# A change to a kernel

A Trainium2 kernel in raw Bass for eight cores. Each change is traced through the code before it is run; then its result is given, and at the end why.

## The inputs

From the reference program:

~~~python
kernel_name = 'mk_macaron_d1_jaxref_1024_4806f2'
def setup_inputs(seed: int = 0):
    np.random.seed(seed)
    _w = jnp.asarray
    def _L0_attn_setup():
        import jax, jax.numpy as jnp
        import numpy as np
        DIM = 1024
        NUM_HEADS = 16
        HEAD_DIM = DIM // NUM_HEADS
        EPS = 1e-06
        def _xavier(key, shape, gain=0.1):
            fan_in, fan_out = (shape[1], shape[0])
            limit = gain * np.sqrt(6.0 / (fan_in + fan_out))
            return jax.random.uniform(key, shape, jnp.float32, -limit, limit)
        def _phi(x):
            return jax.nn.elu(x) + 1.0
        key = jax.random.key(seed)
        kx, kq, kk, kv, ko = jax.random.split(key, 5)
        B, N = (4, 4096)
        return {'x': jax.random.normal(kx, (B, N, DIM), jnp.float32), 'Wq': _xavier(kq, (DIM, DIM)), 'bq': jnp.zeros((DIM,), jnp.float32), 'Wk': _xavier(kk, (DIM, DIM)), 'bk': jnp.zeros((DIM,), jnp.float32), 'Wv': _xavier(kv, (DIM, DIM)), 'bv': jnp.zeros((DIM,), jnp.float32), 'Wo': _xavier(ko, (DIM, DIM)), 'bo': jnp.zeros((DIM,), jnp.float32)}
    _L0_attn_in = _L0_attn_setup()
    def _L0_ffn_setup():
        import jax, jax.numpy as jnp
        import numpy as np
        key = jax.random.key(seed)
        kx, kw = jax.random.split(key)
        x = jax.random.normal(kx, (32, 4096, 1024), dtype=jnp.float32)
        weight = jax.random.normal(kw, (1024, 1024), dtype=jnp.float32) * 0.01
        return {'x': x, 'weight': weight}
    _L0_ffn_in = _L0_ffn_setup()
    _d = {
        "L0_attn_x": _L0_attn_in["x"],
        "L0_attn_Wq": _L0_attn_in["Wq"],
        "L0_attn_bq": _L0_attn_in["bq"],
        "L0_attn_Wk": _L0_attn_in["Wk"],
        "L0_attn_bk": _L0_attn_in["bk"],
        "L0_attn_Wv": _L0_attn_in["Wv"],
        "L0_attn_bv": _L0_attn_in["bv"],
        "L0_attn_Wo": _L0_attn_in["Wo"],
        "L0_attn_bo": _L0_attn_in["bo"],
        "L0_ffn_weight": _L0_ffn_in["weight"],
    }
    _x0 = _d["L0_attn_x"]
    _d["L0_attn_x"] = jax.random.normal(jax.random.fold_in(jax.random.key(seed), 1), (32, 2048, 1024), dtype=_x0.dtype)
    del _x0
    return _d
~~~

## The kernel

This version passes the check below.

~~~python
import numpy as np
from contextlib import ExitStack
import concourse.bass as bass
import concourse.mybir as mybir
from concourse.bass_utils import run_bass_kernel_spmd
F32 = mybir.dt.float32
BF16 = mybir.dt.bfloat16
AF = mybir.ActivationFunctionType
ALU = mybir.AluOpType
NCORE = 8
SEQ_PER_CORE = 4
SEQ_LEN = 2048
D = 1024
P = 128
NJ = SEQ_LEN // P
NT = SEQ_PER_CORE * NJ
HD = 64
LN_EPS = 1e-5
ATT_EPS = 1e-6
NX = 4
NY = 3
NXY = NX + NY
NA = 6
LF = 2
LX = LF + 1
LQ = 2
LN = NJ + 1
LA = LN + 4
LO = LA + 2
YALL = NT - 19
NEND = NT + LQ - LN
NS = 8
HEADS = ((0, 2), (3, 1))
def xbuf(t):
    return t if t < NS else (t - NS) % NX
def xuse(t):
    return 1 if t < NS else (t - NS) // NX + 1 + (xbuf(t) < NS)
def ybuf(t):
    return NX + t % NY if t < YALL else (t - YALL) % NXY
def yuse(t):
    return sum(ybuf(j) == ybuf(t) for j in range(t + 1))
def upto(n):
    return min(max(n, 0), NT)
def build_nc():
    nc = bass.Bass("TRN2", target_bir_lowering=False)
    x = nc.dram_tensor("x", [SEQ_PER_CORE, SEQ_LEN, D], F32, kind="ExternalInput").ap()
    wqT = nc.dram_tensor("wqT", [D, D], F32, kind="ExternalInput").ap()
    wkT = nc.dram_tensor("wkT", [D, D], F32, kind="ExternalInput").ap()
    wvT = nc.dram_tensor("wvT", [D, D], F32, kind="ExternalInput").ap()
    woT = nc.dram_tensor("woT", [D, D], F32, kind="ExternalInput").ap()
    wfT = nc.dram_tensor("wfT", [D, D], F32, kind="ExternalInput").ap()
    bqc = nc.dram_tensor("bqc", [P, 8], F32, kind="ExternalInput").ap()
    bk = nc.dram_tensor("bk", [1, D], F32, kind="ExternalInput").ap()
    bvh = nc.dram_tensor("bvh", [2, D // 2], F32, kind="ExternalInput").ap()
    bo = nc.dram_tensor("bo", [1, D], F32, kind="ExternalInput").ap()
    out = nc.dram_tensor("out", [SEQ_PER_CORE, SEQ_LEN, D], F32, kind="ExternalOutput").ap()
    y1scr = nc.dram_tensor("y1scr", [NT, P, D], F32, kind="Internal").ap()
    def tok(ap3, t):
        return ap3[t // NJ, (t % NJ) * P:(t % NJ + 1) * P, :]
    es = ExitStack()
    with es:
        sb = lambda name, shape, dt: es.enter_context(nc.sbuf_tensor(name, shape, dt))
        sem = lambda name: es.enter_context(nc.semaphore(name))
        sw = sb("sw", [P, 8, D], BF16)
        wk = sb("wk", [P, 8, D], BF16)
        wv = sb("wv", [P, 8, D], BF16)
        wq = sb("wq", [P, 8, D], BF16)
        wo = sb("wo", [P, 8, D], BF16)
        xy = sb("xy", [P, NXY, D], F32)
        u0 = sb("u0", [P, D], BF16)
        u0fm = sb("u0fm", [P, 8, P], BF16)
        u1 = sb("u1", [P, D], BF16)
        u1fm = sb("u1fm", [P, 2, 4, 8, P], BF16)
        kb = sb("kb", [P, D], BF16)
        ek = sb("ek", [P, D], BF16)
        vb = sb("vb", [P, 2 * 8, 66], BF16)
        att = sb("att", [P, NA, 8, 512], BF16)
        stg = att[:, 0:4, :, :].rearrange("p g a b -> p (g a b)").bitcast(F32).rearrange("p (s n) -> p s n", n=D)
        flat2 = lambda ap: ap.rearrange("p a b -> p (a b)")
        x7 = flat2(att[:, 3, 0:4, :]).bitcast(F32)
        xb = lambda t: x7 if t == NXY else xy[:, xbuf(t), :]
        phk = lambda z: flat2(att[:, 4 + z // 4, 2 * (z % 4):2 * (z % 4) + 2, :]) if z < NS else ek[:, :]
        u1b = lambda f: flat2(att[:, 2, 2 * (f % 4):2 * (f % 4) + 2, :]) if f < NS else u1[:, :]
        rd = sb("rd", [P, 2, 512], F32)
        bz = rd[:, 0, :].rearrange("p (c e) -> p c e", e=HD)
        u2 = sb("u2", [P, D], BF16)
        u2fm = sb("u2fm", [P, 2, 8, P], BF16)
        u0b = lambda a: ek[:, :] if a < NS and a % 2 else u0[:, :]
        u0f = lambda f: u2fm[:, f % 2, :, :] if f < NS else u0fm[:, :, :]
        kbb = lambda i: u2[:, :] if i < NS and i % 2 else kb[:, :]
        ident = sb("ident", [P, P], BF16)
        kvz = sb("kvz", [P, 8, HD], BF16)
        zrep = sb("zrep", [P, 8, HD], BF16)
        bk1 = sb("bk1", [P, D], F32)
        bvb = sb("bvb", [P, 8, HD], F32)
        bob = sb("bob", [P, D], F32)
        bqs = sb("bqs", [P, 8], F32)
        bq1 = sb("bq1", [P, 8], F32)
        epsc = sb("epsc", [P, 1], F32)
        epsa = sb("epsa", [P, 1], F32)
        neg1 = sb("neg1", [P, 1], F32)
        st = sb("st", [P, 3, 2, 6], F32)
        mv1 = sb("mv1", [P, NS, 2], F32)
        mv2 = sb("mv2", [P, 2, 2], F32)
        mv3 = sb("mv3", [P, 2, 2], F32)
        ln1 = sb("ln1", [P, NS, 1], F32)
        ln2 = sb("ln2", [P, 2, 1], F32)
        ln3 = sb("ln3", [P, 2, 1], F32)
        rs1 = sb("rs1", [P, NS, 1], F32)
        nm1 = sb("nm1", [P, NS, 1], F32)
        rs2 = sb("rs2", [P, 2, 1], F32)
        rs3 = sb("rs3", [P, 2, 1], F32)
        nm3 = sb("nm3", [P, 2, 1], F32)
        pA = es.enter_context(nc.psum_tensor("pA", [P, 2, 512], F32))
        pB = es.enter_context(nc.psum_tensor("pB", [P, 2, 512], F32))
        pC = es.enter_context(nc.psum_tensor("pC", [P, 2, 512], F32))
        pKV = es.enter_context(nc.psum_tensor("pKV", [P, 2, 512], F32))
        pKv = pKV[:, :, 0:264].rearrange("p b (c e) -> p b c e", e=66)
        pT = pKV[:, :, :].bitcast(BF16).rearrange("p b (c n) -> p b c n", n=P)
        fps = lambda f: pB if f < NS and f % 2 else pA
        kps = lambda i: pC if i < NS and i % 2 == 0 else pB
        flat = lambda ps: ps[:, :, :].rearrange("p b n -> p (b n)")
        gMem, gBk, gBq, gBias = sem("gMem"), sem("gBk"), sem("gBq"), sem("gBias")
        gWq, gWk, gWv, gWo = sem("gWq"), sem("gWk"), sem("gWv"), sem("gWo")
        gStg = [sem(f"gStg{b}") for b in range(8)]
        sSw = sem("sSw")
        vNm1, sU0, sT0, sT1, tT0, tT1 = [sem(n) for n in ("vNm1", "sU0", "sT0", "sT1", "tT0", "tT1")]
        dX = [sem(f"dX{b}") for b in range(NS)]
        dU0T = sem("dU0T")
        dU1T = [sem(f"dU1T{b}") for b in range(8)]
        dU2T = [sem(f"dU2T{b}") for b in range(2)]
        dY1s = [sem(f"dY1s{b}") for b in range(NS)]
        dY1o = [sem(f"dY1o{b}") for b in range(NX)]
        dY1i = [sem(f"dY1i{b}") for b in range(NXY)]
        dOut = [sem(f"dOut{b}") for b in range(NXY)]
        vC, vBk, vMv1, vU0, vY1, vMv2, vU1 = [sem(n) for n in ("vC", "vBk", "vMv1", "vU0", "vY1", "vMv2", "vU1")]
        vBz, vKvz, vKb, vPhiK, vQ, vAt = [sem(n) for n in ("vBz", "vKvz", "vKb", "vPhiK", "vQ", "vAt")]
        vYb, vY2, vMv3, vNm, vY3 = [sem(n) for n in ("vYb", "vY2", "vMv3", "vNm", "vY3")]
        sC, sR1, sR2, sR3, sEK, sV, sEQ, sLd, sRd, sU2 = [
            sem(n) for n in ("sC", "sR1", "sR2", "sR3", "sEK", "sV", "sEQ", "sLd", "sRd", "sU2")]
        tF, tKV, tK, tV, tN, tQ, tA, tF2 = [sem(n) for n in ("tF", "tKV", "tK", "tV", "tN", "tQ", "tA", "tF2")]
        block = es.enter_context(nc.Block())
        SLOTS = range(NT + LO)
        def spilled(e, j):
            if j < NS:
                e.wait_ge(dY1s[j], 16)
            else:
                e.wait_ge(dY1o[xbuf(j)], 16 * ((j - NS) // NX + 1))
        @block.sync
        def _(e):
            def load_x(a):
                e.dma_start(out=xb(a), in_=tok(x, a)).then_inc(dX[xbuf(a)], 16)
            load_x(0)
            for c in range(8):
                e.dma_start(out=stg[:, c, :], in_=wfT[c * P:(c + 1) * P, :]).then_inc(gStg[c], 16)
                if c % 2:
                    if c < 7:
                        load_x((c + 1) // 2)
            for a in range(4, NS):
                if a == 7:
                    e.wait_ge(sSw, 8)
                load_x(a)
            e.wait_ge(gWv, 16)
            for f in range(NS):
                e.wait_ge(vY1, f + 1)
                e.dma_start(out=y1scr[f], in_=xb(f)).then_inc(dY1s[f], 16)
            for i in SLOTS:
                f = i + LF
                if NS <= f < NT:
                    e.wait_ge(vU1, f + 1)
                    e.wait_ge(tQ, 8 * (f // 4 - 1))
                    e.dma_start(out=u1fm[:, (f // 4) % 2, f % 4, :, :], in_=u1[:, :],
                                transpose=True).then_inc(dU1T[f % 8], 16)
                a = i + LX
                if NS <= a < NT:
                    e.wait_ge(vU0, a - NS + 1)
                    e.wait_ge(tF, a)
                    e.dma_start(out=u0fm[:, :, :], in_=u0[:, :], transpose=True).then_inc(dU0T, 16)
                if NS <= a + 2 < NT:
                    j = a + 2 - NX if a + 2 >= NS + NX else a + 2 - NS
                    e.wait_ge(vU1, j + 1)
                    spilled(e, j)
                    load_x(a + 2)
                o = i - LO
                if 0 <= o < NT:
                    e.wait_ge(vY3, o + 1)
                    e.dma_start(out=tok(out, o), in_=xy[:, ybuf(o), :]).then_inc(dOut[ybuf(o)], 16)
                t = i - LA
                if 0 <= t < NT:
                    e.wait_ge(sU2, t + 1)
                    if t >= 2:
                        e.wait_ge(tF2, t - 1)
                    e.dma_start(out=u2fm[:, t % 2, :, :], in_=u2[:, :],
                                transpose=True).then_inc(dU2T[t % 2], 16)
            e.wait_ge(vY3, NT)
            for b in range(NXY):
                e.wait_ge(dOut[b], 16 * sum(ybuf(t) == b for t in range(NT)))
        @block.gpsimd
        def _(e):
            e.memset(epsc[:, :], LN_EPS).then_inc(gMem, 1)
            e.memset(epsa[:, :], ATT_EPS).then_inc(gMem, 1)
            e.memset(neg1[:, :], -1.0).then_inc(gMem, 1)
            e.memset(vb[:, :, HD:66], 1.0).then_inc(gMem, 1)
            e.memset(ident[:, :], 1.0).then_inc(gMem, 1)
            e.wait_ge(gMem, 5)
            e.affine_select(out=ident[:, :], in_=ident[:, :], pattern=[[-1, P]], compare_op=ALU.is_equal,
                            fill=0.0, base=0, channel_multiplier=1).then_inc(gMem, 1)
            e.wait_ge(sSw, 6)
            e.dma_start(out=wk[:, :, :], in_=wkT.rearrange("(c p) d -> p c d", p=P)).then_inc(gWk, 16)
            e.dma_start(out=bk1[:, :], in_=bk[0:1, :].broadcast_to([P, D])).then_inc(gBk, 16)
            e.dma_start(out=wv[:, :, :], in_=wvT.rearrange("(c p) d -> p c d", p=P)).then_inc(gWv, 16)
            e.dma_start(out=bqs[:, :], in_=bqc[:, :]).then_inc(gBq, 16)
            e.dma_start(out=wq[:, :, :], in_=wqT.rearrange("(c p) d -> p c d", p=P)).then_inc(gWq, 16)
            for i in SLOTS:
                if i == 6:
                    e.dma_start(out=bvb[0:64, :, :].rearrange("p c e -> p (c e)"),
                                in_=bvh[0:1, :].broadcast_to([64, D // 2])).then_inc(gBias, 16)
                    e.dma_start(out=bvb[64:128, :, :].rearrange("p c e -> p (c e)"),
                                in_=bvh[1:2, :].broadcast_to([64, D // 2])).then_inc(gBias, 16)
                    e.dma_start(out=bob[:, :], in_=bo[0:1, :].broadcast_to([P, D])).then_inc(gBias, 16)
                f = i + LF
                if NS <= f < NT:
                    e.wait_ge(vY1, f + 1)
                    e.dma_start(out=y1scr[f], in_=xb(f)).then_inc(dY1o[xbuf(f)], 16)
                if 8 <= i < 16:
                    c = i - 8
                    for half, head in enumerate(HEADS[c % 2]):
                        head = 4 * (c // 2) + head
                        e.dma_start(out=wo[half * HD:(half + 1) * HD, c, :],
                                    in_=woT[head * HD:(head + 1) * HD, :]).then_inc(gWo, 16)
                t = i - LA + 1
                if 0 <= t < NT:
                    b = ybuf(t)
                    if yuse(t) >= 2:
                        e.wait_ge(dOut[b], 16 * (yuse(t) - 1))
                    else:
                        spilled(e, max(j for j in range(NT) if xbuf(j) == b))
                    spilled(e, t)
                    e.dma_start(out=xy[:, b, :], in_=y1scr[t]).then_inc(dY1i[b], 16)
        vn = [0]
        def vsync(v, ins):
            vn[0] += 1
            ins.then_inc(vC, 1)
            v.wait_ge(vC, vn[0])
        def bn_two(v, s, src):
            v.bn_stats(st[:, s, 0, :], src[:, 0:512])
            vsync(v, v.bn_stats(st[:, s, 1, :], src[:, 512:1024]))
        def aggr(v, s, mv):
            return v.bn_aggr(mv, st[:, s, :, :].rearrange("p a b -> p (a b)"))
        def phi_q(v, q, k):
            c = 2 * (q % 4) + k
            dst = att[:, (q // 4) % NA, c, :]
            v.wait_ge(sEQ, 2 * q + k + 1)
            vsync(v, v.tensor_scalar(dst, dst, 1.0, None, ALU.min))
            v.scalar_tensor_tensor(dst, pA[:, k, :], bq1[:, c:c + 1], dst, ALU.add, ALU.max).then_inc(vQ, 1)
        def phi_k(v, i):
            v.wait_ge(sEK, i + 1)
            vsync(v, v.tensor_scalar(phk(i), phk(i), 1.0, None, ALU.min))
            v.tensor_tensor(phk(i), phk(i), kbb(i), ALU.max).then_inc(vPhiK, 1)
        def mult_attn(v, n, k):
            num = (pB, pC)[k] if n < NEND else (pA, pKV)[k]
            v.wait_ge(sRd, 2 * n + k + 1)
            v.tensor_tensor(att[:, (n // 4) % NA, 2 * (n % 4) + k, :], num[:, 1, :], rd[:, k, :],
                            ALU.mult).then_inc(vAt, 1)
        def kv_state(v, s):
            v.wait_ge(tKV, NJ * (s + 1))
            if s == 0:
                v.wait_ge(gBias, 48)
            if s >= 1:
                v.wait_ge(tN, 2 * NJ * s)
                v.wait_ge(vAt, 2 * NJ * s)
            for b in range(2):
                c4 = slice(4 * b, 4 * b + 4)
                zb = pKv[:, b, :, HD:HD + 1].broadcast_to([P, 4, HD])
                v.tensor_tensor(bz[:, c4, :], bvb[:, c4, :], zb, ALU.mult).then_inc(vBz, 1)
                v.tensor_copy(zrep[:, c4, :], zb)
                v.wait_ge(vBz, 2 * s + b + 1)
                kv = v.tensor_tensor(kvz[:, c4, :], pKv[:, b, :, 0:HD], bz[:, c4, :], ALU.add)
            kv.then_inc(vKvz, 1)
        @block.vector
        def _(v):
            def norm0(a):
                v.wait_ge(sR1, a + 1)
                if a == NS:
                    v.wait_ge(tT0, NS)
                else:
                    v.wait_ge(dU0T, 16 * (a - NS))
                v.tensor_scalar(u0[:, :], xb(a), mv1[:, a % NS, 0:1], rs1[:, a % NS, :],
                                ALU.subtract, ALU.mult).then_inc(vU0, 1)
            def stats0(a):
                v.wait_ge(dX[xbuf(a)], 16 * xuse(a))
                bn_two(v, 0, xb(a))
                if a >= NS:
                    v.wait_ge(sR1, a - NS + 1)
                aggr(v, 0, mv1[:, a % NS, :]).then_inc(vMv1, 1)
            def neg_mean0(a):
                v.wait_ge(vMv1, a + 1)
                v.tensor_scalar(nm1[:, a, :], mv1[:, a, 0:1], -1.0, None, ALU.mult).then_inc(vNm1, 1)
            def stats1(f):
                v.wait_ge(vY1, f + 1)
                bn_two(v, 1, xb(f))
                if f >= 2:
                    v.wait_ge(sR2, f - 1)
                aggr(v, 1, mv2[:, f % 2, :]).then_inc(vMv2, 1)
            def resid1(f):
                v.wait_ge(tF, f + 1)
                v.scalar_tensor_tensor(xb(f), flat(fps(f)), 0.5, xb(f), ALU.mult, ALU.add).then_inc(vY1, 1)
            def norm1(f):
                v.wait_ge(sR2, f + 1)
                v.tensor_scalar(u1b(f), xb(f), mv2[:, f % 2, 0:1], rs2[:, f % 2, :],
                                ALU.subtract, ALU.mult).then_inc(vU1, 1)
            def k_half(i, h):
                v.wait_ge(tK, 2 * i + h + 1)
                if h == 0 and i >= 2:
                    v.wait_ge(vPhiK, i - 1 if i < NS else i)
                v.tensor_tensor(kbb(i)[:, h * 512:(h + 1) * 512], kps(i)[:, h, :],
                                bk1[:, h * 512:(h + 1) * 512], ALU.add).then_inc(vKb, 1)
            for a in range(4):
                stats0(a)
                neg_mean0(a)
            for f in range(NS):
                resid1(f)
                if f == 0:
                    v.wait_ge(sSw, 8)
                stats1(f)
                if f + 4 < NS:
                    stats0(f + 4)
                    neg_mean0(f + 4)
                if f >= 4:
                    v.wait_ge(tT1, f - 3)
                norm1(f)
            v.wait_ge(gBk, 16)
            v.tensor_scalar(bk1[:, :], bk1[:, :], 1.0, None, ALU.add).then_inc(vBk, 1)
            v.wait_ge(vBk, 1)
            for i in range(NS):
                if i == 1:
                    v.wait_ge(sU0, NS)
                for h in range(2):
                    k_half(i, h)
                if i >= 1:
                    phi_k(v, i - 1)
            phi_k(v, NS - 1)
            for i in SLOTS:
                a, f, n, q, z, t, o = i + LX, i + LF, i - LN, i - LQ, i - 1, i - LA, i - LO
                hasF, hasN, hasQ = 0 <= f < NT, 0 <= n < NT, 0 <= q < NT
                last = 0 <= z < NT and z % NJ == NJ - 1
                hasF = hasF and f >= NS
                if NS <= a < NT:
                    stats0(a)
                if hasN and hasF:
                    v.wait_ge(tN, 2 * n + 2)
                    mult_attn(v, n, 0)
                if hasF:
                    resid1(f)
                if hasN and hasF:
                    mult_attn(v, n, 1)
                if last and hasF:
                    kv_state(v, z // NJ)
                if hasF:
                    stats1(f)
                if NS <= i < NT:
                    k_half(i, 0)
                if hasF:
                    if f > NS:
                        v.wait_ge(dU1T[(f - 1) % 8], 16 * ((f - 1) // 8))
                    norm1(f)
                if NS <= i < NT:
                    k_half(i, 1)
                if NS <= a < NT:
                    norm0(a)
                if NS <= i < NT:
                    phi_k(v, i)
                if hasQ:
                    if q == 0:
                        v.wait_ge(gBq, 16)
                        vsync(v, v.tensor_scalar(bq1[:, :], bqs[:, :], 1.0, None, ALU.add))
                    phi_q(v, q, 0)
                if hasN and hasQ and not hasF:
                    v.wait_ge(tN, 2 * n + 2)
                    mult_attn(v, n, 0)
                    mult_attn(v, n, 1)
                if last and not hasF:
                    kv_state(v, z // NJ)
                if hasQ:
                    phi_q(v, q, 1)
                if 0 <= t < NT:
                    yb = xy[:, ybuf(t), :]
                    v.wait_ge(dY1i[ybuf(t)], 16 * yuse(t))
                    v.tensor_tensor(yb, yb, bob[:, :], ALU.add).then_inc(vYb, 1)
                    v.wait_ge(tA, t + 1)
                    v.wait_ge(vYb, t + 1)
                    v.tensor_tensor(yb, flat(pB), yb, ALU.add).then_inc(vY2, 1)
                if hasN and not hasQ:
                    v.wait_ge(tN, 2 * n + 2)
                    mult_attn(v, n, 0)
                    mult_attn(v, n, 1)
                if 0 <= t < NT:
                    v.wait_ge(vY2, t + 1)
                    bn_two(v, 2, yb)
                    if t >= 2:
                        v.wait_ge(sU2, t - 1)
                    aggr(v, 2, mv3[:, t % 2, :]).then_inc(vMv3, 1)
                    v.wait_ge(vMv3, t + 1)
                    v.tensor_scalar(nm3[:, t % 2, :], mv3[:, t % 2, 0:1], -1.0, None, ALU.mult).then_inc(vNm, 1)
                if 0 <= o < NT:
                    v.wait_ge(tF2, o + 1)
                    yb = xy[:, ybuf(o), :]
                    v.scalar_tensor_tensor(yb, flat(pC), 0.5, yb, ALU.mult, ALU.add).then_inc(vY3, 1)
        sn = [0]
        def rstd(e, var, tmp, dst, done):
            sn[0] += 1
            e.activation(tmp, var, AF.Ln, bias=epsc[:, :]).then_inc(sC, 1)
            e.wait_ge(sC, sn[0])
            e.activation(dst, tmp, AF.Exp, scale=-0.5).then_inc(done, 1)
        def rden(e, den, dst, k):
            e.activation(dst, den, AF.Ln, bias=epsa[:, :]).then_inc(sLd, 1)
            e.wait_ge(sLd, k)
            e.activation(dst, dst, AF.Exp, scale=-1.0).then_inc(sRd, 1)
        @block.scalar
        def _(e):
            def rstd1(a):
                e.wait_ge(vMv1, a + 1)
                if a >= 2 * NS:
                    e.wait_ge(vU0, a - 2 * NS + 1)
                rstd(e, mv1[:, a % NS, 1:2], ln1[:, a % NS, :], rs1[:, a % NS, :], sR1)
            def rstd2(f):
                e.wait_ge(vMv2, f + 1)
                if f >= 2:
                    e.wait_ge(vU1, f - 1)
                rstd(e, mv2[:, f % 2, 1:2], ln2[:, f % 2, :], rs2[:, f % 2, :], sR2)
            def norm0(a):
                rstd1(a)
                e.wait_ge(sR1, a + 1)
                e.wait_ge(vNm1, a + 1)
                sn[0] += 1
                e.activation(nm1[:, a, :], nm1[:, a, :], AF.Identity, scale=rs1[:, a, :]).then_inc(sC, 1)
                e.wait_ge(sC, sn[0])
                if a >= 2:
                    e.wait_ge(tT0, a - 1)
                e.activation(u0b(a), xb(a), AF.Identity, bias=nm1[:, a, :], scale=rs1[:, a, :]).then_inc(sU0, 1)
            def evict0(a):
                e.wait_ge(tT0, a + 1)
                if a >= 2:
                    e.wait_ge(tF, a - 1)
                e.copy(u0f(a), pT[:, 0, :, :]).then_inc(sT0, 1)
            def evict1(f):
                e.wait_ge(tT1, f + 1)
                e.copy(u1fm[:, f // 4, f % 4, :, :], pT[:, 1, :, :]).then_inc(sT1, 1)
            def sign(c):
                e.wait_ge(gStg[c], 16)
                e.sign(sw[:, c, :], stg[:, c, :]).then_inc(sSw, 1)
            def exp_k(i):
                e.wait_ge(vKb, 2 * i + 2)
                e.activation(phk(i), kbb(i), AF.Exp, bias=neg1[:, :]).then_inc(sEK, 1)
            def rdens(n):
                x_, y_ = (pB, pC) if n < NEND else (pA, pKV)
                e.wait_ge(tN, 2 * n + 1)
                if n >= 1:
                    e.wait_ge(vAt, 2 * n)
                rden(e, x_[:, 0, :], rd[:, 0, :], 2 * n + 1)
                rden(e, y_[:, 0, :], rd[:, 1, :], 2 * n + 2)
            e.wait_ge(gMem, 6)
            norm0(0)
            for c in range(0, 2):
                sign(c)
            evict0(0)
            norm0(1)
            for c in range(2, 4):
                sign(c)
            evict0(1)
            norm0(2)
            for c in range(4, 6):
                sign(c)
            norm0(3)
            for c in range(6, 8):
                sign(c)
            for f in range(NS):
                if f + 2 < NS:
                    evict0(f + 2)
                rstd2(f)
                if f + 4 < NS:
                    norm0(f + 4)
                if f >= 2:
                    evict1(f - 2)
            for i in range(NS):
                if i < 2:
                    evict1(NS - 2 + i)
                exp_k(i)
            for i in SLOTS:
                a, f, n, q, t = i + LX, i + LF, i - LN, i - LQ, i - LA
                hasF, hasN, hasQ = 0 <= f < NT, 0 <= n < NT, 0 <= q < NT
                hasF = hasF and f >= NS
                if hasN and not hasQ or hasN and hasF:
                    rdens(n)
                if NS <= a < NT:
                    rstd1(a)
                if hasF:
                    rstd2(f)
                if NS <= i < NT:
                    e.wait_ge(tKV, i)
                    exp_k(i)
                if q == 0:
                    e.wait_ge(gBq, 16)
                if hasQ and q % 4 == 0 and q // 4 >= NA:
                    e.wait_ge(tA, 4 * (q // 4 - NA + 1))
                for k in range(2):
                    if hasQ:
                        c = 2 * (q % 4) + k
                        e.wait_ge(tQ, 2 * q + k + 1)
                        e.activation(att[:, (q // 4) % NA, c, :], pA[:, k, :], AF.Exp,
                                     bias=bqs[:, c:c + 1]).then_inc(sEQ, 1)
                    if k == 0 and hasN and hasQ and not hasF:
                        rdens(n)
                if 0 <= i < NT:
                    if i >= 1:
                        e.wait_ge(tKV, i)
                    for h in range(2):
                        e.wait_ge(tV, 2 * i + h + 1)
                        e.copy(vb[:, 8 * h:8 * h + 8, 0:HD],
                               pC[:, h, :].rearrange("p (g e) -> p g e", e=HD)).then_inc(sV, 1)
                if 0 <= t < NT:
                    e.wait_ge(vMv3, t + 1)
                    rstd(e, mv3[:, t % 2, 1:2], ln3[:, t % 2, :], rs3[:, t % 2, :], sR3)
                    e.wait_ge(sR3, t + 1)
                    e.wait_ge(vNm, t + 1)
                    sn[0] += 1
                    e.activation(nm3[:, t % 2, :], nm3[:, t % 2, :], AF.Identity, scale=rs3[:, t % 2, :]).then_inc(sC, 1)
                    e.wait_ge(sC, sn[0])
                    if t >= 1:
                        e.wait_ge(dU2T[(t - 1) % 2], 16 * ((t - 1) // 2 + 1))
                    e.activation(u2[:, :], xy[:, ybuf(t), :], AF.Identity, bias=nm3[:, t % 2, :],
                                 scale=rs3[:, t % 2, :]).then_inc(sU2, 1)
        def proj_half(e, dst, lhs, w_sb, h):
            for c in range(8):
                mm = e.matmul(dst, lhs(c), w_sb[:, c, h * 512:(h + 1) * 512], start=(c == 0), stop=(c == 7))
            return mm
        @block.tensor
        def _(e):
            def den_num(i, kb_done):
                n, t, o = i - LN, i - LA, i - LO
                X, Y = (pB, pC) if n < NEND else (pA, pKV)
                e.wait_ge(vKvz, n // NJ + 1)
                e.wait_ge(vQ, 2 * n + 2 if n < NEND else 2 * NT)
                if n >= 1:
                    e.wait_ge(vAt, 2 * n)
                e.wait_ge(vKb, kb_done)
                e.wait_ge(sV, 2 * upto(i))
                if n < NEND:
                    if t >= 1:
                        e.wait_ge(vY2, upto(t))
                    if o >= 1:
                        e.wait_ge(vY3, upto(o))
                g, c = (n // 4) % NA, 2 * (n % 4)
                for bank, w in ((0, zrep), (1, kvz)):
                    e.matmul(X[0:HD, bank, :], w[0:HD, c, :], att[0:HD, g, c, :],
                             start=True, stop=True, tile_position=(0, 0))
                    e.matmul(Y[HD:P, bank, :], w[HD:P, c, :], att[HD:P, g, c, :],
                             start=True, stop=True, tile_position=(HD, HD))
                    e.matmul(X[HD:P, bank, :], w[0:HD, c + 1, :], att[0:HD, g, c + 1, :],
                             start=True, stop=True, tile_position=(0, HD))
                    e.matmul(Y[0:HD, bank, :], w[HD:P, c + 1, :], att[HD:P, g, c + 1, :],
                             start=True, stop=True, tile_position=(HD, 0)).then_inc(tN, 1)
            def ffn(f, i, hasN):
                e.wait_ge(vY1, f)
                if f < NS:
                    e.wait_ge(sT0, f + 1)
                else:
                    e.wait_ge(dU0T, 16 * (f - NS + 1))
                for h in range(2):
                    mm = proj_half(e, fps(f)[:, h, :], lambda c: u0f(f)[:, c, :], sw, h)
                    if h == 0 and hasN:
                        den_num(i, 2 * i)
                mm.then_inc(tF, 1)
            def transp0(a):
                e.wait_ge(sU0, a + 1)
                if a >= 1:
                    e.wait_ge(sT0, a)
                for c in range(8):
                    mm = e.transpose(pT[:, 0, c, :], u0b(a)[:, c * P:(c + 1) * P], ident[:, :])
                mm.then_inc(tT0, 1)
            def transp1(f):
                e.wait_ge(vU1, f + 1)
                if f >= 1:
                    e.wait_ge(sT1, f)
                for c in range(8):
                    mm = e.transpose(pT[:, 1, c, :], u1b(f)[:, c * P:(c + 1) * P], ident[:, :])
                mm.then_inc(tT1, 1)
            def kv_update(z):
                e.wait_ge(vPhiK, z + 1)
                e.wait_ge(sV, 2 * z + 2)
                if z == 0:
                    e.wait_ge(sT1, NS)
                elif z % NJ == 0:
                    e.wait_ge(vKvz, z // NJ)
                for hd in range(16):
                    r, c = HD * (hd % 2), hd // 2
                    mm = e.matmul(pKv[r:r + HD, c // 4, c % 4, :], phk(z)[:, hd * HD:(hd + 1) * HD], vb[:, hd, :],
                                  start=(z % NJ == 0 and c % 4 == 0), stop=(z % NJ == NJ - 1 and c % 4 == 3),
                                  tile_position=(0, r), skip_group_check=True)
                mm.then_inc(tKV, 1)
            def proj_k(i, h):
                proj_half(e, kps(i)[:, h, :], lambda c: u1fm[:, (i // 4) % 2, i % 4, c, :], wk, h).then_inc(tK, 1)
            e.wait_ge(gMem, 6)
            transp0(0)
            e.wait_ge(sT0, 1)
            for c in range(8):
                if c == 2:
                    transp0(1)
                e.wait_ge(sSw, c + 1)
                for h in range(2):
                    mm = e.matmul(pA[:, h, :], u0f(0)[:, c, :], sw[:, c, h * 512:(h + 1) * 512],
                                  start=(c == 0), stop=(c == 7))
            mm.then_inc(tF, 1)
            transp0(2)
            for f in range(1, NS):
                if f >= 2:
                    e.wait_ge(vY1, f - 1)
                e.wait_ge(sT0, f + 1)
                for h in range(2):
                    mm = proj_half(e, fps(f)[:, h, :], lambda c: u0f(f)[:, c, :], sw, h)
                mm.then_inc(tF, 1)
                if f + 2 < NS:
                    transp0(f + 2)
                if f >= 2:
                    transp1(f - 2)
            e.wait_ge(gWk, 16)
            for i in range(NS):
                e.wait_ge(sT1, i + 1)
                if i == 1:
                    e.wait_ge(vY1, NS)
                if i >= 2:
                    e.wait_ge(vKb, 2 * i - 2)
                for h in range(2):
                    proj_k(i, h)
                if i < 2:
                    transp1(NS - 2 + i)
            for i in SLOTS:
                f, n, q, t, o, z = i + LF, i - LN, i - LQ, i - LA, i - LO, i - 1
                hasF, hasN, hasQ = NS <= f < NT, 0 <= n < NT, 0 <= q < NT
                if hasN and not hasQ:
                    den_num(i, 2 * NT)
                if hasF:
                    if q >= 1:
                        e.wait_ge(vQ, 2 * q)
                    ffn(f, i, hasN)
                if 0 <= z < NT and f >= NS:
                    kv_update(z)
                if NS <= i < NT:
                    e.wait_ge(dU1T[i % 8], 16 * (i // 8))
                    e.wait_ge(vKb, 2 * i)
                    if t >= 1:
                        e.wait_ge(vY2, t)
                    nb = upto(n + 1) if hasF else upto(n)
                    for h in range(2):
                        if nb >= 1:
                            e.wait_ge((sLd, vAt)[h], 2 * nb - 1)
                        proj_k(i, h)
                if hasQ:
                    g = q // 4
                    e.wait_ge(vY1, max(NS, upto(f + 1)))
                    if q == 0:
                        e.wait_ge(gWq, 16)
                    if q >= 1:
                        e.wait_ge(vQ, 2 * q)
                    if q % 4 == 0:
                        for j in range(q, q + 4):
                            if j >= NS:
                                e.wait_ge(dU1T[j % 8], 16 * (j // 8))
                for k in range(2):
                    if hasQ:
                        c = 2 * (q % 4) + k
                        for kc in range(8):
                            mm = e.matmul(pA[:, k, :], wq[:, kc, c * P:(c + 1) * P], u1fm[:, g % 2, :, kc, :],
                                          start=(kc == 0), stop=(kc == 7))
                        mm.then_inc(tQ, 1)
                    if k == 0 and hasN and hasQ and not hasF:
                        den_num(i, 2 * upto(i + 1))
                if 0 <= z and f < NS:
                    kv_update(z)
                if 0 <= i < NT:
                    if i == 0:
                        e.wait_ge(gWv, 16)
                        e.wait_ge(vKb, 2 * NS)
                    if o >= 1:
                        e.wait_ge(vY3, o)
                    if i >= 1:
                        e.wait_ge(sV, 2 * i)
                    for h in range(2):
                        if n >= 0:
                            e.wait_ge((sLd, vAt)[h], 2 * n + 2)
                        proj_half(e, pC[:, h, :], lambda c: u1fm[:, (i // 4) % 2, i % 4, c, :], wv, h).then_inc(tV, 1)
                nd = min(n + 1, NEND)
                if 0 <= t < NT:
                    if t == 0:
                        e.wait_ge(gWo, 256)
                    e.wait_ge(vAt, 8 * (t // 4 + 1))
                    e.wait_ge(vKb, 2 * upto(i + 1))
                    if t >= 1:
                        e.wait_ge(vY2, t)
                    for h in range(2):
                        e.wait_ge((sLd, vAt)[h], 2 * nd - 1)
                        mm = proj_half(e, pB[:, h, :],
                                       lambda c: att[:, (t // 4) % NA, c, (t % 4) * P:(t % 4 + 1) * P], wo, h)
                    mm.then_inc(tA, 1)
                if 0 <= o < NT:
                    e.wait_ge(dU2T[o % 2], 16 * (o // 2 + 1))
                    e.wait_ge(sV, 2 * upto(i + 1))
                    if o >= 1:
                        e.wait_ge(vY3, o)
                    for h in range(2):
                        e.wait_ge((sLd, vAt)[h], 2 * nd)
                        mm = proj_half(e, pC[:, h, :], lambda c: u2fm[:, o % 2, c, :], sw, h)
                    mm.then_inc(tF2, 1)
    return nc
def kernel(L0_attn_x, L0_attn_Wq, L0_attn_bq, L0_attn_Wk, L0_attn_bk,
           L0_attn_Wv, L0_attn_bv, L0_attn_Wo, L0_attn_bo, L0_ffn_weight):
    xs = np.ascontiguousarray(np.asarray(L0_attn_x, dtype=np.float32))
    wqT = np.ascontiguousarray(np.asarray(L0_attn_Wq, dtype=np.float32).T)
    wkT = np.ascontiguousarray(np.asarray(L0_attn_Wk, dtype=np.float32).T)
    wvT = np.ascontiguousarray(np.asarray(L0_attn_Wv, dtype=np.float32).T)
    woT = np.ascontiguousarray(np.asarray(L0_attn_Wo, dtype=np.float32).T)
    wfT = np.ascontiguousarray(np.asarray(L0_ffn_weight, dtype=np.float32).T)
    biases = {
        "bqc": np.ascontiguousarray(np.asarray(L0_attn_bq, dtype=np.float32).reshape(8, P).T),
        "bk": np.ascontiguousarray(np.asarray(L0_attn_bk, dtype=np.float32).reshape(1, D)),
        "bvh": np.ascontiguousarray(
            np.asarray(L0_attn_bv, dtype=np.float32).reshape(8, 2, HD).transpose(1, 0, 2).reshape(2, D // 2)),
        "bo": np.ascontiguousarray(np.asarray(L0_attn_bo, dtype=np.float32).reshape(1, D)),
    }
    nc = build_nc()
    in_maps = []
    for k in range(NCORE):
        m = {"x": np.ascontiguousarray(xs[k*SEQ_PER_CORE:(k+1)*SEQ_PER_CORE]),
             "wqT": wqT, "wkT": wkT, "wvT": wvT, "woT": woT, "wfT": wfT}
        m.update(biases)
        in_maps.append(m)
    res = run_bass_kernel_spmd(nc, in_maps, core_ids=list(range(NCORE)))
    return np.concatenate([np.asarray(res.results[k]["out"]) for k in range(NCORE)], axis=0)
~~~

## The check

Each version is built for the chip and then run in the instruction-level simulator with its race detector on. The run must end, and the outputs must be finite and agree with the reference within bounds. A version can fail by a data race, a semaphore race, a deadlock, NaN or inf, wrong values, a read of memory that it has not written, or a refusal by the build. The simulator fills memory that was never written with NaN and refuses most reads of bytes that still belong to an earlier tile.

## Change 1, to the kernel above

~~~diff
--- before.py
+++ after.py
@@ -27,7 +27,8 @@
 LN = NJ + 1
 LA = LN + 4
 LO = LA + 2
-YALL = NT - 19
+YALL = NT - 24
+NLATE = NT - 2
 NEND = NT + LQ - LN
 NS = 8
 HEADS = ((0, 2), (3, 1))
@@ -119,6 +120,7 @@
         pT = pKV[:, :, :].bitcast(BF16).rearrange("p b (c n) -> p b c n", n=P)
         fps = lambda f: pB if f < NS and f % 2 else pA
         kps = lambda i: pC if i < NS and i % 2 == 0 else pB
+        ops = lambda o: pA if o == NLATE else pC
         flat = lambda ps: ps[:, :, :].rearrange("p b n -> p (b n)")
         gMem, gBk, gBq, gBias = sem("gMem"), sem("gBk"), sem("gBq"), sem("gBias")
         gWq, gWk, gWv, gWo = sem("gWq"), sem("gWk"), sem("gWv"), sem("gWo")
@@ -228,13 +230,17 @@
                         head = 4 * (c // 2) + head
                         e.dma_start(out=wo[half * HD:(half + 1) * HD, c, :],
                                     in_=woT[head * HD:(head + 1) * HD, :]).then_inc(gWo, 16)
-                t = i - LA + 1
-                if 0 <= t < NT:
+                for t in (range(i - LA + 1, i - LA + 2) if i < YALL + LA else
+                          range(i - LA + 1 + (i > YALL + LA), i - LA + 3)):
+                    if not 0 <= t < NT:
+                        continue
                     b = ybuf(t)
                     if yuse(t) >= 2:
                         e.wait_ge(dOut[b], 16 * (yuse(t) - 1))
                     else:
-                        spilled(e, max(j for j in range(NT) if xbuf(j) == b))
+                        j = max(j for j in range(NT) if xbuf(j) == b)
+                        e.wait_ge(vU1, j + 1)
+                        spilled(e, j)
                     spilled(e, t)
                     e.dma_start(out=xy[:, b, :], in_=y1scr[t]).then_inc(dY1i[b], 16)
         vn = [0]
@@ -405,7 +411,7 @@
                 if 0 <= o < NT:
                     v.wait_ge(tF2, o + 1)
                     yb = xy[:, ybuf(o), :]
-                    v.scalar_tensor_tensor(yb, flat(pC), 0.5, yb, ALU.mult, ALU.add).then_inc(vY3, 1)
+                    v.scalar_tensor_tensor(yb, flat(ops(o)), 0.5, yb, ALU.mult, ALU.add).then_inc(vY3, 1)
         sn = [0]
         def rstd(e, var, tmp, dst, done):
             sn[0] += 1
@@ -477,11 +483,11 @@
             for f in range(NS):
                 if f + 2 < NS:
                     evict0(f + 2)
+                if f >= 2:
+                    evict1(f - 2)
                 rstd2(f)
                 if f + 4 < NS:
                     norm0(f + 4)
-                if f >= 2:
-                    evict1(f - 2)
             for i in range(NS):
                 if i < 2:
                     evict1(NS - 2 + i)
@@ -705,11 +711,13 @@
                 if 0 <= o < NT:
                     e.wait_ge(dU2T[o % 2], 16 * (o // 2 + 1))
                     e.wait_ge(sV, 2 * upto(i + 1))
-                    if o >= 1:
-                        e.wait_ge(vY3, o)
+                    if o == NLATE:
+                        e.wait_ge(vAt, 2 * NT)
+                    elif o >= 1:
+                        e.wait_ge(vY3, o if o < NLATE else o - 1)
                     for h in range(2):
                         e.wait_ge((sLd, vAt)[h], 2 * nd)
-                        mm = proj_half(e, pC[:, h, :], lambda c: u2fm[:, o % 2, c, :], sw, h)
+                        mm = proj_half(e, ops(o)[:, h, :], lambda c: u2fm[:, o % 2, c, :], sw, h)
                     mm.then_inc(tF2, 1)
     return nc
 def kernel(L0_attn_x, L0_attn_Wq, L0_attn_bq, L0_attn_Wk, L0_attn_bk,
~~~

### Trace

1. Hunks in order.
 - Constants: `YALL` goes 45 → 40 and `NLATE` = 62 is new. With NT=64, LA=21, LO=23 and NEND=49, `ybuf` changes for y tiles from 40 on (xy slots 0–6, semaphores `dY1i`, `dOut`).
 - `ops(o)` is pA for o=62 and pC otherwise.
 - gpsimd: y loads run one slot earlier from slot 61 on, and a first use of an xy slot gains a `vU1` wait.
 - Vector: the last residual reads `flat(ops(o))`.
 - Scalar prologue: `evict1(f - 2)` moves ahead of `rstd2(f)`.
 - Tensor: o=62 waits on `vAt` instead of `vY3`, o=63 waits for one `vY3` less, and the destination is `ops(o)`.

2. Is each y tile loaded exactly once? For i<61 the range is the single t=i-20: i=20 gives t=0 and i=60 gives t=40. At i=61, `range(41 + 0, 43)` gives 41 and 42. At i=62, `range(42 + 1, 44)` gives 43. After that t=i-19: i=63 gives 44 and i=82 gives 63. Slots 83–86 give t≥64, which `continue` skips, as it does negative t. Each tile appears once, in order. In `j = max(j for j in ...)` the generator has its own `j`, so the name is sound.

3. Which slots do the tiles use? For t<40 the slot is 4+t%3, so 37→5, 38→6, 39→4. For t≥40: 40→0, 41→1, 42→2, 43→3, 44→4, 45→5, 46→6, 47→0. First uses are t=0,1,2 (slots 4,5,6) and t=40..43 (slots 0..3).
 The last x tiles in slots 0..3 are 60,61,62,63, since (60-8)%4=0. No `load_x` follows them there.

4. Can the load of y 43 overwrite x/y1 tile 63 while it is in use? Accessors of `xb(63)` are the x load, `stats0`, `norm0`, `resid1`, `stats1`, `norm1` and the spill `out=y1scr[f], in_=xb(f)`. `norm1` is the last on Vector, and its `vU1` increment is awaited as 64. Earlier Vector readers precede it in a strict FIFO queue, and the bn_stats pair ends in `vsync`.
 The spill is covered by `spilled(e, 63)`, `dY1o[3]` ≥ 16·14. Slot 3 is spilled for 11,15,...,63, which is 14 spills, so the wait asks for all of them. Tiles 40, 41 and 42 have the same form, with `vU1` ≥ 61, 62, 63. For t=0..2, j is 4,5,6: `vU1` ≥ 5,6,7 comes from the prologue and `dY1s[j]` covers the spill. Scalar's read of `xb(a)` for a<8 precedes the transpose and FFN that lead to `vY1`.

5. Can those earlier loads deadlock? At gpsimd i=61 the spill of f=63 is issued first, then t=41 needs `vU1` ≥ 62 and t=42 needs 63. Vector passes `norm1(62)` in slot 60, whose y tile 39 was loaded at i=59. At i=62, t=43 needs `vU1` ≥ 64, from slot 61; there `norm1(63)` precedes the use of y 40. Spill 62 was issued at i=60 and spill 63 at i=61. No wait points forward.

6. Reuse waits: t=44 has `yuse`=15 (tiles 0,3,...,39 are 14), so it waits `dOut[4]` ≥ 224. Output 39 is issued by sync in slot 62, ahead of that slot's u2 transpose. It needs `vY3` ≥ 40 from Vector slot 62, which uses y 41, loaded at i=61. t=45 follows output 37 and t=46 output 38, both earlier.
 From t=47 the predecessor is t-7, output in slot t+16. Vector then needs only y up to t-5, already loaded because gpsimd issues in order. The last, t=63, waits for output 56 in slot 79, which needs y 58. This closes.

7. Do two DMAs share a semaphore in flight? The Trainium skill's DMA page warns that a threshold can be filled by a later DMA's early completions. A second load on `dY1i[b]` starts only after `dOut[b]` of the preceding tile, which depends on that tile's load through `vYb` and `vY3`. A second output on `dOut[b]` depends on the reload. Spills on one `dY1o` are separated by `spilled(e, j)` before the reload of x. Each threshold has one possible source, and sync's final counts use the same `ybuf`.

8. Output o=62 goes to pA in slot 85. Earlier pA uses are FFN f≥8, Q (last q=63, slot 65) and `den_num` for n≥49 with X=pA (last n=63, slot 80). Could Scalar or Vector still be reading pA? `e.wait_ge(vAt, 2 * NT)` asks for 128, exactly two per n. `mult_attn` reads bank 1 and increments `vAt` after waiting for `sRd`, which follows Scalar's Ln read of bank 0. The earlier Q reads are covered by `vQ` ≥ 128 in `den_num`, and `resid1` by `vY1`. No reader of either pA bank remains.

9. Does losing `vY3` at o=62 uncover anything else? The operands are `u2fm[:, 0]`, guarded by `dU2T[0]` ≥ 16·32, and `sw`. Vector may be reading pC for o=61 while PE writes pA, which are different banks. At o=63, `o - 1` = 62 asks for `vY3` of outputs 0..61, so the last pC read (o=61) is done. Vector's read of o=62 from pA may overlap the write to pC, again in other banks. The `nd` waits stay at 98, below 128. The PSUM page's bank-collision rule is respected.

10. Vector's side: `flat(ops(o))` waits `tF2` ≥ o+1, so 63 for pA and 64 for pC. One PSUM input with one SBUF input is the same operand form as before. `proj_half` starts both banks with `start=(c == 0)`, so old accumulation does not enter.

11. Scalar prologue: can `evict1(f - 2)` before `rstd2(f)` close a cycle? It needs `tT1` ≥ f-1, from the end of PE trip f. At f=2 that trip needs `vY1` ≥ 1, `sT0` ≥ 3 (evict0(2), scalar trip 0), `sU0` ≥ 5 (norm0(4), trip 0), `sT0` ≥ 4 (evict0(3), trip 1), then `vU1` ≥ 1, which needs `rstd2(0)` from trip 0. None depends on scalar trip 2 beyond `evict0(4)`, itself fed by `transp0(4)` ahead of `transp1(0)`.
 At f=5: `sU0` ≥ 8 is norm0(7) in scalar trip 3, `vU1` ≥ 4 needs `rstd2(3)`, and `sT1` ≥ 3 is evict1(2) in trip 4. At f=7: `sT0` ≥ 8 is evict0(7) in trip 5, `vU1` ≥ 6 needs `rstd2(5)`, and `sT1` ≥ 5 is evict1(4) in trip 6. Vector's `norm1(f)` waits only `tT1` ≥ f-3, an earlier transpose. No cycle.

12. Does that move break a count or a buffer? `evict1` does not touch `sn`, so the `sC` thresholds keep their order. It writes `u1fm[:, f // 4, f % 4]`, first read by `proj_k` after `sT1` ≥ i+1. Its source, pT bank 1, is rewritten only after `sT1` ≥ f. This also holds.

13. Every changed access has an ordering wait and no cycle appears. The riskiest new access is the load of y 43 into slot 3 over tile 63, closed by `e.wait_ge(vU1, j + 1)` with `spilled(e, j)`; next is the write of pA for o=62, closed by `e.wait_ge(vAt, 2 * NT)`. The arithmetic is unchanged apart from the bank used. The forecast is a pass.

Verdict before the run: it passes the check (chance of passing: 94 in 100).

### Result

The version passed the check. It also gave the right result on a Trainium2 chip.

## Why change 1 passed

A near version failed with a data race:

~~~text
RaceCondition: Single-core race (core 0)
WRITE(xy) without proper synchronization with prior op READ(xy) which is DVE instruction #1445, but this WRITE is only synchronized with DVE instructions through #1439. The current op is SDMA packets on SWDGE queue 0 (qPoolDynamic) engines 0,1,2,3,4,5,6,7,8,9,10,11,12,13,14,15 (#123 on engine 0).
[cut]
~~~

From that version to this one:

~~~diff
--- before.py
+++ after.py
@@ -239,5 +239,7 @@
                         e.wait_ge(dOut[b], 16 * (yuse(t) - 1))
                     else:
-                        spilled(e, max(j for j in range(NT) if xbuf(j) == b))
+                        j = max(j for j in range(NT) if xbuf(j) == b)
+                        e.wait_ge(vU1, j + 1)
+                        spilled(e, j)
                     spilled(e, t)
                     e.dma_start(out=xy[:, b, :], in_=y1scr[t]).then_inc(dY1i[b], 16)
~~~

The place most exposed is the gpsimd load of y tile 43 into `xy` slot 3. With `YALL` = 40 it is issued at i=62, and tile 63's `norm1(63)` reads that slot in Vector slot 61. The new `e.wait_ge(vU1, j + 1)`, here `vU1` ≥ 64, holds the load until that last read is done.

The near version kept only `spilled(e, j)`. That proves the spill landed, and the spill's own `vY1` wait orders gpsimd only after `resid1(63)`. The message says the same: the WRITE of `xy` by `qPoolDynamic` is ordered through DVE #1439, but #1445 still reads. Without the waits, slot 61 runs `resid1`, `mult_attn`, two `bn_stats`, `bn_aggr`, `k_half`, `norm1`, six on from the first. Counted from Vector's first instruction, again without waits, `resid1(63)` is number 1439 and `norm1(63)` number 1445, the two numbers in the message. Tiles 40 to 42 were covered by later `vY1` waits.

In the kernel before the change, slot 3 was first loaded by tile 48 at i=68. Tile 44's `dOut` wait at i=64 had already ordered gpsimd behind output 41, in Vector slot 64, after `norm1(63)`.

The deciding rule, that a completed spill does not order other readers that its issuing engine had not waited for before it, comes from the code and the message.

The trace in hindsight. Step 4 decided it: it listed every accessor of `xb(63)`, named `norm1` as the last and closed it with `vU1` ≥ 64, the line the near version lacks. Step 5 rightly found no forward wait.

Step 11 has one false statement: "`norm1(f)` waits only `tT1` ≥ f-3". It also waits `sR2` ≥ f+1, produced by `rstd2(f)`, which the change places after `evict1(f - 2)`. That adds no cycle, because `evict1(f - 2)` needs `tT1` ≥ f-1, which rests on `norm1(f-2)`.

Step 8's list of earlier pA uses is incomplete: by `fps`, the prologue's FFN tiles 0, 2, 4 and 6 also write pA. Their reads by `resid1` are covered by `vY1` as well, so the conclusion stands.

The other counts recompute. The passing run and the right result on the chip settle the moved eviction and the pA write for o=62. No step rested on left-out lines.

To carry over. When a DMA load into a reused buffer is moved earlier, list every reader of the old contents and check that the load is ordered after each of them; of the other engines' reads, a spill's completion covers only those that its issuing engine had waited for before it.
